# A change to a kernel

A Trainium2 kernel in raw Bass. Each change is traced through the code before it is run; then its result is given, and at the end why.

## The inputs

From the reference program:

~~~python
kernel_name = 'mk_seq_preln_d1_jaxref_r4_102af7'
~~~

The reference program's inputs, by name, type and shape:

~~~text
L0_attn_x: float32 [8, 512, 256]
L0_attn_qkv_w: float32 [768, 256]
L0_attn_out_w: float32 [256, 256]
L0_ffn_w1_w: float32 [1024, 256]
L0_ffn_w1_s: float32 [1024]
L0_ffn_w2_w: float32 [1024, 256]
L0_ffn_w2_s: float32 [1024]
L0_ffn_h1_w: float32 [1024, 1024]
L0_ffn_h1_s: float32 [1024]
L0_ffn_h2_w: float32 [1024, 1024]
L0_ffn_h2_s: float32 [1024]
L0_ffn_w3_w: float32 [256, 1024]
L0_ffn_w3_s: float32 [256]
~~~

## The kernel

This version passes the check below. Parts that the changes do not touch are left out, as marked.

~~~python
import concourse.bass as bass
from concourse import mybir
from contextlib import ExitStack
F32 = mybir.dt.float32
F32R = mybir.dt.float32r
U16 = mybir.dt.uint16
I32 = mybir.dt.int32
ALU = mybir.AluOpType
ACT = mybir.ActivationFunctionType
AX = mybir.AxisListType
P = 128
NB, SEQ, EMB = 8, 512, 256
HEADS, HD = 16, 16
HID = 1024
NT = SEQ // P
NF = EMB // P
NH = HID // P
HPT = P // HD
NGLOB = 4
# ... lines 20 to 22 left out
UH = 4
UNITS = NT * HEADS // UH
GROUPS = HEADS // UH
LATER = UNITS - GROUPS
FAR = UNITS - 2 * GROUPS
KEYS = 2 * P
COLS = KEYS + NGLOB
SM_RING = 4
PARTS = 4
# ... lines 32 to 42 stand in the diff
W_H2 = W_H1 + NH * HID
W_DN = W_H2 + NH * HID
W_COLS = W_DN + NH * EMB
# ... lines 46 to 53 stand in the diff
FFN_TILES = GATED + DEEP
HALVES = 2 * UNITS
B6_USES = 1 + 2 * NT
DOWN_BANKS = (3, 6, 3, 6)
B6_PROJECTED = (2, 4, 6, 8)
def tile_at(n, lag):
    i, rest = divmod(n - lag, GROUPS)
    return i if rest == 0 and 0 <= i < NT else None
def layer_kernel(nc, x, qkvT, outT, ffn_w, ffn_s, s3row, rope, mask, small, out):
    x_v = x.rearrange("b (t p) e -> b p t e", p=P)
    out_v = out.rearrange("b (t p) e -> b t p e", p=P)
    qk_scratch = [nc.dram_tensor(f"qk_scratch{f}", (2, PAIRS // NF, P, SEQ), F32, kind="Internal").ap()
# ... lines 66 to 68 left out
    with ctx:
        def sem(name):
            return ctx.enter_context(nc.semaphore(name))
        base = (nc.sbuf_base + 31) // 32 * 32
        arena_bytes = (nc.sbuf_usable_end - base) // 32 * 32 - 64
        ctx.enter_context(nc.sbuf_tensor("arena", [P, arena_bytes // 4], F32))
        used = [base]
        def sb(name, shape, dt=F32, at=None):
            size = 4
            for n in shape[1:]:
                size *= n
            if at is None:
                at = used[0]
                used[0] = (at + size + 31) // 32 * 32
                assert used[0] <= base + arena_bytes, (name, used[0] - base, arena_bytes)
            return nc.alloc_sbuf_tensor_at(name, shape, dt, offset=at)
        W = sb("W", [P, W_COLS], F32R)
        a_at = used[0]
        a_hi = sb("a_hi", [P, NH, SEQ], F32R)
        a_lo = sb("a_lo", [P, NH, SEQ], F32R)
        b_at = used[0]
# ... lines 90 to 98 stand in the diff
        split_at = used[0]
        x2_hi = sb("x2_hi", [P, NF, SEQ], F32R)
        x2_lo = sb("x2_lo", [P, NF, SEQ], F32R)
        split = sb("split", [P, 4, SEQ], F32R, at=split_at)
        Sm0 = sb("Sm0", [P, GROUPS, UH, P], at=split_at)
        x_in = sb("x_in", [P, NT, EMB])
# ... lines 105 to 116 stand in the diff
        gmin = sb("gmin", [P, 2, HEADS])
        smin = sb("smin", [P, STAT_RING, UH])
        rowsum = sb("rowsum", [P, STAT_RING, UH])
# ... lines 120 to 125 left out
        mv2 = sb("mv2", [P, NT, 2])
        ve2 = sb("ve2", [P, NT])
# ... lines 128 to 134 stand in the diff
        out_w = sb("out_w", [P, NF, EMB])
        scales = sb("scales", [P, 4, NH])
        s3 = sb("s3", [P, EMB])
        cos_sin = sb("cos_sin", [P, 2, SEQ])
        msk = sb("msk", [P, 2, KEYS])
        consts = sb("consts", [P, small.shape[1]])
        at = 0
        ident = consts[:, at:at + P]
# ... lines 143 to 156 stand in the diff
        bank = [ctx.enter_context(nc.psum_tensor(f"bank{i}", [P, 512], F32)) for i in range(8)]
        attn_loaded = sem("attn_loaded")
# ... lines 159 to 175 left out
        cos_done = sem("cos_done")
        sin_done = sem("sin_done")
# ... lines 178 to 183 stand in the diff
        down_scaled = sem("down_scaled")
# ... lines 185 to 191 stand in the diff
        gs_done = sem("gs_done")
        b6_free = sem("b6_free")
# ... lines 194 to 205 left out
        pv_done = sem("pv_done")
        pv_even_kept = sem("pv_even_kept")
        pv_kept = sem("pv_kept")
# ... lines 209 to 224 left out
        def at_round(b, per, n):
            return b * per + n
# ... lines 227 to 229 left out
        def _(sp):
            def load_x(b):
                sp.dma_start(x_in[:, :, :], x_v[b]).then_inc(x_loaded, 16)
            def store_y(b):
                for t in range(NT):
                    sp.wait_ge(y_done, at_round(b, NT, t + 1))
                    sp.dma_start(out_v[b, t], x_res[:, t, :]).then_inc(y_stored, 16)
# ... lines 237 to 258 stand in the diff
                        sp.nop(nofuse=True)
                if t >= 2:
                    sp.wait_ge(s_done, at_round(b, HALVES, 2 * GROUPS * (t - 1)))
# ... lines 262 to 269 left out
            sp.dma_start(consts[:, :], small).then_inc(attn_loaded, 16)
            sp.dma_start(qkv_w[:, :, :], qkvT).then_inc(attn_loaded, 16)
            sp.dma_start(cos_sin[:, :, :], rope).then_inc(attn_loaded, 16)
            sp.dma_start(msk[:, :, :], mask).then_inc(attn_loaded, 16)
            sp.dma_start(out_w[:, :, :], outT).then_inc(attn_loaded, 16)
            sp.dma_start(scales[:, :, :], ffn_s).then_inc(attn_loaded, 16)
            sp.dma_start(s3[:, :], s3row.broadcast_to([P, EMB])).then_inc(attn_loaded, 16)
            def save_weights(n):
                c0, c1 = W_PARTS[n]
# ... lines 279 to 286 stand in the diff
            save_weights(3)
            for n, (c0, c1) in enumerate(W_PARTS):
                sp.wait_ge(scratch_written[n], 16)
                sp.dma_start(W[:, c0:c1].bitcast(F32), w_scratch[:, c0:c1]).then_inc(w_loaded[n], 16)
            sp.wait_ge(low_found, 1)
            sp.dma_start(low_row[0:1, :].rearrange("a (p o) -> a p o", o=1), low_all[:, :])\
                .then_inc(low_moved, 16)
            def one_round(b):
                load_stacks(b, 0)
                load_stacks(b, 1)
# ... lines 297 to 305 stand in the diff
                one_round(b)
                next_x(b)
                prepare(b + 1)
            one_round(NB - 1)
            store_y(NB - 1)
            sp.wait_ge(y_stored, 16 * NT * NB)
        @block.tensor
        def _(pe):
            def ln1_transposes(b):
                for t in range(NT):
                    pe.wait_ge(xn1_done, at_round(b, NT, t + 1))
                    for f in range(NF):
                        mm = nc.tensor.transpose(bank[4 + f][:, t * P:(t + 1) * P],
                                                 xn[:, t, f * P:(f + 1) * P], ident)
                        if t == NT - 1:
                            mm.then_inc(ln1_turned, 1)
            def qk_projection(b):
                pe.wait_ge(xnT_done, at_round(b, NF, NF))
                for n in range(2 * NF):
                    f, kind = n // 2, n % 2
                    col = kind * EMB + f * P
                    for kk in range(NF):
                        mm = nc.tensor.matmul(bank[[6, 7, 4, 5][n]][:, :], qkv_w[:, kk, col:col + P],
                                              featT[:, kk, :], start=(kk == 0), stop=(kk == NF - 1))
                    mm.then_inc(qk_done, 1)
            def v_projection(b):
                for t in range(NT):
                    pe.wait_ge(rot_done, at_round(b, 2 * NF, t + 1))
                    for kk in range(NF):
# ... lines 335 to 343 stand in the diff
                elif t >= 2:
                    pe.wait_ge(y_done, at_round(b, NT, t - 1))
                for kk in range(NH):
                    for part, h in enumerate((a_hi, a_lo)):
# ... lines 348 to 351 left out
                        mm = nc.tensor.matmul(bank[DOWN_BANKS[t]][:, 0:EMB], lhsT, rhs,
                                              start=(kk == 0 and part == 0), stop=(kk == NH - 1 and part == 1))
                mm.then_inc(down_done, 1)
            def out_projection(b, i):
                pe.wait_ge(b6_free, at_round(b, B6_USES, B6_PROJECTED[i] - 1))
                pe.wait_ge(pv_kept, at_round(b, NT, i + 1))
                for f in range(NF):
                    mm = nc.tensor.matmul(bank[6][:, 0:EMB], featT[:, f, i * P:(i + 1) * P], out_w[:, f, :],
                                          start=(f == 0), stop=(f == NF - 1))
                mm.then_inc(o_done, 1)
            def ln2_transposes(b, i):
                pe.wait_ge(b6_free, at_round(b, B6_USES, B6_PROJECTED[i]))
                pe.wait_ge(xn2_done, at_round(b, NT, i + 1))
# ... lines 365 to 375 stand in the diff
                        for f in range(NF):
                            col = (i * NF + f) * HPT * NGLOB
                            mm = nc.tensor.matmul(bank[6][:, col:col + HPT * NGLOB],
                                                  q[:, f, (i + 2) * P:(i + 3) * P],
                                                  Kg[:, f, :, :].rearrange("p h j -> p (h j)"), start=True, stop=True)
                    mm.then_inc(g_done, 1)
                def scores(n):
# ... lines 383 to 386 left out
                    for half in range(2):
# ... lines 388 to 390 left out
                        for c2 in range(2):
                            rows = slice(half * PARTS * HD, (half + 1) * PARTS * HD)
                            pair = g * UH // 2 + c2
                            mm = nc.tensor.matmul(bank[hs % 3][:, c2 * KEYS + lo:(c2 + 1) * KEYS],
                                                  Qs[rows, pair, i % 2, :],
                                                  Ks[rows, pair, i * P + lo - P:(i + 1) * P], start=True, stop=True)
                        mm.then_inc(s_done, 1)
                def transposes(n):
                    i = n // GROUPS
                    pe.wait_ge(norm_done, at_round(b, UNITS, n + 1))
# ... lines 401 to 407 stand in the diff
                    if i == 0:
                        return
                    m = n - GROUPS
                    if m:
                        pe.wait_ge(prev_kept, at_round(b, LATER, m))
                    for c in range(UH):
                        mm = nc.tensor.transpose(bank[4][:, c * P:(c + 1) * P], Sm[:, n % SM_RING, c, 0:P], ident)
                    mm.then_inc(prev_turned, 1)
# ... lines 416 to 423 left out
                def weighted_values(n):
                    i, g = n // GROUPS, n % GROUPS
                    f = g * UH // HPT
                    pe.wait_ge(cur_kept, at_round(b, UNITS, n + 1))
                    if i:
                        pe.wait_ge(prev_kept, at_round(b, LATER, n - GROUPS + 1))
                        if i > 1:
# ... lines 431 to 451 stand in the diff
                    if 0 <= n - T_LAG < UNITS:
                        transposes(n - T_LAG)
                    if 0 <= n - PV_LAG < UNITS:
                        weighted_values(n - PV_LAG)
                    if n == G_STEP:
# ... lines 457 to 464 stand in the diff
                        wait(kk)
# ... lines 466 to 468 left out
                    for part, h in enumerate((h_hi, h_lo)):
                        rhs = h[:, kk, :].bitcast(F32) if general else h[:, kk, :]
                        mm = nc.tensor.matmul(out, lhsT, rhs, start=(kk == 0 and part == 0),
                                              stop=(kk == tiles - 1 and part == 1))
                return mm
            def gated_tile(b, s, general):
# ... lines 475 to 480 stand in the diff
                    pe.wait_ge(b6_free, at_round(b, B6_USES, B6_PROJECTED[NT // 2 * (half + 1) - 1] + 1))
                if s >= 4:
                    pe.wait_ge(ffn_free, at_round(b, FFN_TILES, s - 3))
                for u in range(2):
                    mm = ffn_tile(bank[s % 4][:, u * HALF:(u + 1) * HALF], W_UP + u * NF * HID, HID, m,
# ... lines 486 to 494 stand in the diff
                    gated_tile(b, s, general)
                for layer, (w_at, h_hi, h_lo) in enumerate(((W_H1, a_hi, a_lo), (W_H2, b_hi, b_lo))):
                    for m in range(NH):
                        before = GATED + NH * layer
                        pe.wait_ge(ffn_free, at_round(b, FFN_TILES, before + m - 3))
                        n = layer * NH + m
                        if n == LN1_TILE and not last:
                            ln1_transposes(b + 1)
                        if n == QK_TILE and not last:
                            qk_projection(b + 1)
                        wait = None
                        if m == 0:
                            def wait(kk, before=before):
                                if kk >= NH - 4:
                                    pe.wait_ge(ffn_free, at_round(b, FFN_TILES, before - NH + kk + 1))
                        ffn_tile(bank[m % 4][:, :], w_at, HID, m, h_hi, h_lo, NH, general, wait)\
                            .then_inc(deep_done, 1)
                if not last:
                    v_projection(b + 1)
            pe.wait_ge(attn_loaded, 16 * N_CONST)
# ... lines 515 to 530 stand in the diff
                rounds(True)
# ... lines 532 to 534 left out
        def _(act):
            def keep_xnT(b):
                for f in range(NF):
                    act.wait_ge(ln1_turned, at_round(b, NF, f + 1))
                    nc.scalar.copy(featT[:, f, :], bank[4 + f][:, :]).then_inc(xnT_done, 1)
            def split_hi(b, n):
# ... lines 541 to 564 stand in the diff
                def exponentials(n):
                    i, r = n // GROUPS, n % STAT_RING
                    c0, c1 = (0 if i else P), (COLS if i > 1 else KEYS)
                    act.wait_ge(s_free, at_round(b, HALVES, 2 * n + 2))
                    for c in range(UH):
                        row = unit_scores(n, c0, c1)[:, c, :]
                        ex = nc.scalar.activation(row, row, ACT.Exp, bias=smin[:, r, c:c + 1], scale=-1.0,
                                                  accum_out=rowsum[:, r, c:c + 1])
                    ex.then_inc(exp_done, 1)
                def keep_prev(n):
                    act.wait_ge(prev_turned, at_round(b, LATER, n - GROUPS + 1))
                    act.wait_ge(pv_done, at_round(b, UNITS, n - 1))
                    nc.scalar.copy(PT[:, n % 2, 0, :, :].rearrange("p c q -> p (c q)"), bank[4][:, :])\
                        .then_inc(prev_kept, 1)
                    if n >= 2 * GROUPS:
# ... lines 580 to 587 stand in the diff
                        keep_prev(n - T_LAG)
                    if n < UNITS:
                        exponentials(n)
                    if first and n >= STEPS - CHECKS:
                        check_weights(n - (STEPS - CHECKS))
            def check_weights(n):
                c1 = (n + 1) * CHECK
                part = [c1 <= end for _, end in W_PARTS].index(True)
                act.wait_ge(w_loaded[part], 16)
# ... lines 597 to 600 left out
            def ffn_hidden(b, last):
                def up_hi(s):
                    half, m = s // NH, s % NH
# ... lines 604 to 611 stand in the diff
                        act.wait_ge(mul_done, at_round(b, GATED, s - 1))
                    nc.scalar.activation(silu[:, s % 2, :], bank[s % 4][:, 0:HALF], ACT.Silu,
# ... lines 614 to 620 stand in the diff
                    layer, m = n // NH, n % NH
                    h_hi = (b_hi, a_hi)[layer]
                    ps = bank[m % 4][:, :]
                    s = scales[:, 2 + layer, m:m + 1]
                    if n == LN1_TILE and not last:
                        keep_xnT(b + 1)
                    act.wait_ge(deep_done, at_round(b, DEEP, n + 1))
                    nc.scalar.activation(h_hi[:, m, :], ps, ACT.Gelu, scale=s)
                    nc.scalar.activation(ps, ps, ACT.Gelu, scale=s).then_inc(gelu_done, 1)
                    if n in SPLIT_TILES and not last:
                        split_hi(b + 1, SPLIT_TILES.index(n))
                if not last:
                    keep_v(b + 1)
# ... lines 634 to 646 left out
        def _(dve):
            def ln1_stats(b, t):
                if t == 0:
                    dve.wait_ge(x_loaded, at_round(b, 16, 16))
                nc.vector.bn_stats(bn1[:, t, :], x_in[:, t, :]).then_inc(bn1_done, 1)
                dve.wait_ge(bn1_done, at_round(b, NT, t + 1))
                dve.nop(nofuse=True)
                nc.vector.bn_aggr(mv1[:, t, :], bn1[:, t, :]).then_inc(mv1_done, 1)
            def ln1_apply(b, t):
                dve.wait_ge(rstd1_done, at_round(b, NT, t + 1))
                nc.vector.tensor_scalar(xn[:, t, :], x_in[:, t, :], mv1[:, t, 0:1], rstd1[:, t:t + 1],
                                        ALU.subtract, ALU.mult).then_inc(xn1_done, 1)
            def rope(b, n):
                src = bank[[6, 7, 4, 5][n]]
                dst = (q, k)[n % 2][:, n // 2, :]
# ... lines 662 to 664 left out
                nc.vector.tensor_tensor(dst, src[:, :], cos_sin[:, 0, :], ALU.mult).then_inc(cos_done, 1)
                nc.vector.stream_shuffle(rot[:, n % 2, :], src[:, :], [p ^ 1 for p in range(32)])\
                    .then_inc(rot_done, 1)
            def split_lo(b, n):
                f, kind = n // 2, n % 2
                dve.wait_ge(qkhi_done, at_round(b, 2 * NF, n + 1))
                nc.vector.scalar_tensor_tensor(split[:, 2 * kind + 1, :], (q, k)[kind][:, f, :], SPLIT_SCALE[kind],
                                               split[:, 2 * kind, :].bitcast(F32), ALU.mult, ALU.subtract)\
# ... lines 673 to 683 stand in the diff
                    Kg[:, :, :, :], k[:, :, 0:NGLOB].unsqueeze(2).broadcast_to([P, NF, HPT, NGLOB]),
                    headmask.unsqueeze(1).unsqueeze(3).broadcast_to([P, NF, HPT, NGLOB]), ALU.mult).then_inc(kg_done, 1)
            def finish_y(b, t):
                ps = bank[DOWN_BANKS[t]][:, 0:EMB]
                dve.wait_ge(down_done, at_round(b, NT, t + 1))
# ... lines 689 to 700 stand in the diff
                    dve.wait_ge(y_stored, at_round(b, 16 * NT, 0))
                nc.vector.tensor_tensor(x_res[:, i, :], x_in[:, i, :], bank[6][:, 0:EMB], ALU.add)\
# ... lines 703 to 708 left out
            def ln2_apply(b, i):
                dve.wait_ge(rstd2_done, at_round(b, NT, i + 1))
                nc.vector.tensor_scalar(xn[:, i, :], x_res[:, i, :], mv2[:, i, 0:1], rstd2[:, i:i + 1],
                                        ALU.subtract, ALU.mult).then_inc(xn2_done, 1)
            def keep_x2lo(b, i):
                dve.wait_ge(x2hi_done, at_round(b, NT, i + 1))
                nc.vector.tensor_tensor(
                    x2_lo[:, :, i * P:(i + 1) * P], bank[6][:, 0:EMB].rearrange("p (f q) -> p f q", f=NF),
                    x2_hi[:, :, i * P:(i + 1) * P].bitcast(F32), ALU.subtract).then_inc(b6_free, 1)
            def attention(b, first):
# ... lines 719 to 749 left out
                def inverse_sums(n):
                    r = n % STAT_RING
                    dve.wait_ge(exp_done, at_round(b, UNITS, n + 1))
                    nc.vector.reciprocal(rinv[:, r, :], rowsum[:, r, :]).then_inc(rinv_done, 1)
                def keep_cur(n):
                    dve.wait_ge(cur_turned, at_round(b, UNITS, n + 1))
                    if n >= 2:
                        dve.wait_ge(pv_done, at_round(b, UNITS, n - 1))
                    nc.vector.tensor_copy(PT[:, n % 2, 1, :, :].rearrange("p c q -> p (c q)"), bank[5][:, :])\
                        .then_inc(cur_kept, 1)
# ... lines 760 to 769 stand in the diff
                        keep_cur(n - T_LAG)
# ... lines 771 to 777 left out
            def low_bits():
# ... lines 779 to 781 left out
                nc.vector.tensor_reduce(low_max[:, :], low_row[:, :], AX.X, ALU.max).then_inc(low_found, 1)
                dve.wait_ge(low_found, 2)
                nc.vector.tensor_scalar(low_int[:, :], low_max[:, :], 0.0, None, ALU.is_gt).then_inc(low_ready, 1)
            def ffn_hidden(b, last):
                def up_lo(s):
                    half, m = s // NH, s % NH
                    cols = slice(half * HALF, (half + 1) * HALF)
# ... lines 789 to 796 stand in the diff
                    nc.vector.scalar_tensor_tensor(up, up, scales[:, 1, s % NH:s % NH + 1], silu[:, s % 2, :],
# ... lines 798 to 806 stand in the diff
                    h_hi, h_lo = ((b_hi, b_lo), (a_hi, a_lo))[layer]
                    dve.wait_ge(gelu_done, at_round(b, DEEP, n + 1))
# ... lines 809 to 825 stand in the diff
                ln1_apply(0, t)
            dve.wait_ge(attn_loaded, 16 * N_CONST)
            for n in range(2 * NF):
# ... lines 829 to 836 stand in the diff
                attention(b, False)
                ffn_hidden(b, False)
# ... lines 839 to 843 left out
        def _(pool):
            def rsqrt(b, t, mv, ve, rstd, stats, ve_done, done):
                pool.wait_ge(stats, at_round(b, NT, t + 1))
                pool.nop(nofuse=True)
                nc.gpsimd.tensor_scalar(ve[:, t:t + 1], mv[:, t, 1:2], LN_EPS, None, ALU.add).then_inc(ve_done, 1)
                pool.wait_ge(ve_done, at_round(b, NT, t + 1))
                nc.gpsimd.tensor_tensor(rstd[:, t:t + 1], ve[:, t:t + 1], minus_half, ALU.pow).then_inc(done, 1)
# ... lines 851 to 853 left out
            def rope(b):
                for n in range(2 * NF):
                    dst = (q, k)[n % 2][:, n // 2, :]
                    pool.wait_ge(rot_done, at_round(b, 2 * NF, n + 1))
                    nc.gpsimd.tensor_tensor(rot[:, n % 2, :], rot[:, n % 2, :], cos_sin[:, 1, :], ALU.mult)\
                        .then_inc(sin_done, 1)
# ... lines 860 to 865 stand in the diff
                for n in range(UNITS):
                    i, r = n // GROUPS, n % STAT_RING
                    c0, c1 = (0 if i else P), KEYS
                    pool.wait_ge(rinv_done, at_round(b, UNITS, n + 1))
                    if i > 1:
                        nc.gpsimd.tensor_tensor(
                            Pg[:, n % SM_RING, :].rearrange("p (c j) -> p c j", j=NGLOB),
                            Sm[:, n % SM_RING, :, KEYS:COLS],
                            rinv[:, r, :].unsqueeze(2).broadcast_to([P, UH, NGLOB]), ALU.mult).then_inc(pg_done, 1)
                    rows = unit_scores(n, c0, c1)
                    nc.gpsimd.tensor_tensor(rows, rows, rinv[:, r, :].unsqueeze(2).broadcast_to([P, UH, c1 - c0]),
                                            ALU.mult).then_inc(norm_done, 1)
                    if (t := tile_at(n, RES_LAG - 1)) is not None:
                        ln2(b, t)
# ... lines 880 to 891 stand in the diff
                ** (np.arange(0, HD, 2, dtype=np.float32) / np.float32(HD))).astype(np.float32)
    freqs = np.outer(np.arange(SEQ, dtype=np.float32), inv_freq).astype(np.float32)
# ... lines 894 to 898 left out
def masks(np):
    qi, kj = np.arange(P)[:, None], np.arange(P)[None, :]
    before, own = np.where(kj >= qi, 0.0, FAR_OFF), np.where(kj <= qi, 0.0, FAR_OFF)
    before_1 = np.where((kj >= qi) | (kj < NGLOB), 0.0, FAR_OFF)
# ... lines 903 to 916 stand in the diff
    import concourse.bacc as bacc
# ... lines 918 to 922 left out
    order = (heads[:, None] * HD + np.arange(HD)[None, :]).reshape(-1)
# ... lines 924 to 927 left out
    window, small = masks(np)
# ... lines 929 to 942 left out
~~~

## The check

Each version is built for the chip and then run in the instruction-level simulator with its race detector on. The run must end, and the outputs must be finite and agree with the reference within bounds. A version can fail by a data race, a semaphore race, a deadlock, NaN or inf, wrong values, a read of memory that it has not written, or a refusal by the build. The simulator fills memory that was never written with NaN and refuses most reads of bytes that still belong to an earlier tile.

## Change 1, to the kernel above

~~~diff
--- before.py
+++ after.py
@@ -32,11 +32,11 @@
 PAIRS = HEADS // 2
 SPLIT_SCALE = (-SCALE, 1.0)
 Q_PARTS, K_PARTS = (0, 0, 1, 1), (2, 3, 2, 3)
-SAVES = 2 * PARTS
+SAVES = PARTS
 LOADS = 2 * NF
 STAT_RING = 4
 T_LAG, PV_LAG = 3, 4
-HEADS_LAG, O_LAG, RES_LAG, APPLY_LAG, TURN_LAG, SPLIT_LAG = 8, 9, 10, 11, 12, 13
+HEADS_LAG, O_LAG, RES_LAG, APPLY_LAG, TURN_LAG, SPLIT_LAG = 8, 9, 10, 11, 12, 12
 STEPS = UNITS + PV_LAG
 G_STEP = 2 * GROUPS - 2
 W_UP, W_H1 = 0, 2 * NF * HID
@@ -46,8 +46,8 @@
 W_PARTS = [(W_UP, W_H1), (W_H1, W_H2), (W_H2, W_DN), (W_DN, W_COLS)]
 CHECK = 2048
 CHECKS = W_COLS // CHECK
-STATS_TILE, APPLY_TILE, LN1_TILE, QK_TILE = 0, 1, 5, 6
-SPLIT_TILES = (8, 9, 12, 13)
+STATS_TILE, APPLY_TILE, LN1_TILE, QK_TILE = 0, 2, 5, 6
+SPLIT_TILES = (8, 9, 11, 12)
 HALF = SEQ // 2
 GATED = 2 * NH
 DEEP = 2 * NH
@@ -90,9 +90,9 @@
         b_hi = sb("b_hi", [P, NH, SEQ], F32R)
         b_lo = sb("b_lo", [P, NH, SEQ], F32R)
         Sm = sb("Sm", [P, SM_RING, UH, COLS], at=b_at - SM_RING * UH * COLS * 4)
-        PgT = sb("PgT", [UH * NGLOB, 2, P], at=a_at)
-        junk = sb("junk", [P, CHECK], U16, at=a_at + 2 * P * 4)
-        assert 2 * P * 4 + 2 * CHECK + SM_RING * UH * COLS * 4 <= b_at - a_at
+        PgT = sb("PgT", [UH * NGLOB, 2, P], at=b_at - SM_RING * UH * COLS * 4 - 2 * P * 4)
+        junk = sb("junk", [P, CHECK], U16, at=a_at + NH * SEQ * 2)
+        assert NH * SEQ * 2 + 2 * CHECK + 2 * P * 4 + SM_RING * UH * COLS * 4 <= b_at - a_at
         Ks = sb("Ks", [P, PAIRS, SEQ], F32R, at=b_at)
         Qs = sb("Qs", [P, PAIRS, 2, P], F32R, at=b_at + PAIRS * SEQ * 4)
         PT = sb("PT", [P, 2, 2, UH, P], at=b_at + PAIRS * (SEQ + 2 * P) * 4)
@@ -105,12 +105,14 @@
         x_res = sb("x_res", [P, NT, EMB])
         featT = sb("featT", [P, NF, SEQ])
         q = sb("q", [P, NF, SEQ])
+        k_at = used[0]
         k = sb("k", [P, NF, SEQ])
-        v = sb("v", [P, NT, EMB])
+        v_even = sb("v_even", [P, NT, EMB])
+        v_odd = sb("v_odd", [P, NT, EMB], at=k_at)
         xn = sb("xn", [P, NT, EMB])
         rot = xn[:, :, :].rearrange("p (r t) e -> p r (t e)", r=2)
         silu = xn
-        Vg = sb("Vg", [UH * NGLOB, EMB])
+        Vg = sb("Vg", [UH * NGLOB, 2, EMB])
         Kg = sb("Kg", [P, NF, HPT, NGLOB])
         Pg = sb("Pg", [P, SM_RING, UH * NGLOB])
         Gs = sb("Gs", [P, 2, HEADS, NGLOB])
@@ -128,7 +130,7 @@
         rstd2 = sb("rstd2", [P, NT])
         low_sum = sb("low_sum", [P, CHECKS])
         low_all = sb("low_all", [P, 1])
-        low_row = sb("low_row", [1, P])
+        low_row = sb("low_row", [1, P], at=a_at + NH * SEQ * 2 + 2 * CHECK)
         low_max = sb("low_max", [1, 1])
         low_int = sb("low_int", [1, 1], I32)
         qkv_w = sb("qkv_w", [P, NF, 3 * EMB])
@@ -143,14 +145,12 @@
         at += P
         headmask = consts[:, at:at + HPT]
         at += HPT
-        even_odd = consts[:, at:at + 2]
-        at += 2
         minus_half = consts[:, at:at + 1]
         at += 1
         pick_glob = consts[:, at:at + UH * NGLOB]
         at += UH * NGLOB
-        vg_mask = consts[0:UH * NGLOB, at:at + UH]
-        at += UH
+        vg_mask = consts[0:UH * NGLOB, at:at + 4 * UH].rearrange("p (u c) -> p u c", u=2)
+        at += 4 * UH
         assert at == small.shape[1]
         def unit_scores(n, lo=0, hi=KEYS):
             return Sm[:, n % SM_RING, :, lo:hi] if n >= GROUPS else Sm0[:, n, :, lo - P:hi - P]
@@ -178,6 +178,8 @@
         rope_done = sem("rope_done")
         v_done = sem("v_done")
         v_kept = sem("v_kept")
+        v_zeroed = sem("v_zeroed")
+        v_set = sem("v_set")
         vg_done = sem("vg_done")
         vg_kept = sem("vg_kept")
         down_done = sem("down_done")
@@ -185,7 +187,7 @@
         y_done = sem("y_done")
         qkhi_done = sem("qkhi_done")
         split_done = sem("split_done")
-        split_saved = [sem(f"split_saved{f}") for f in range(NF)]
+        split_saved = [[sem(f"split_saved{f}{kind}") for kind in "qk"] for f in range(NF)]
         stacked = [sem(f"stacked{t}") for t in range(NT)]
         kg_done = sem("kg_done")
         g_done = sem("g_done")
@@ -237,22 +239,25 @@
             def next_x(b):
                 sp.wait_ge(x1_done, at_round(b, NT, NT))
                 load_x(b + 1)
-            def save_split(b, f):
-                sp.wait_ge(split_done, at_round(b, 2 * NF, 2 * f + 2))
+            def save_split(b, f, kind):
+                sp.wait_ge(split_done, at_round(b, 2 * NF, 2 * f + kind + 1))
                 sp.nop(nofuse=True)
-                if not (isinstance(b, int) and b == 0):
+                if f == 0 and kind == 0 and not (isinstance(b, int) and b == 0):
                     for t in range(NT):
                         sp.wait_ge(stacked[t], at_round(b, 16 * LOADS, 0))
                         sp.nop(nofuse=True)
-                for kind, order in enumerate((Q_PARTS, K_PARTS)):
-                    rows = qk_scratch[f][kind].rearrange("s (e a d) c -> a s e d c", e=2, a=PARTS)
-                    for part in range(PARTS):
-                        sp.dma_start(rows[part].rearrange("s e d c -> (s e) d c"),
-                                     split[:, order[part], :].bitcast(F32)).then_inc(split_saved[f], 16)
+                rows = qk_scratch[f][kind].rearrange("s (e a d) c -> a s e d c", e=2, a=PARTS)
+                for part, source in enumerate((Q_PARTS, K_PARTS)[kind]):
+                    sp.dma_start(rows[part].rearrange("s e d c -> (s e) d c"),
+                                 split[:, source, :].bitcast(F32)).then_inc(split_saved[f][kind], 16)
+            def prepare(b):
+                for f in range(NF):
+                    for kind in range(2):
+                        save_split(b, f, kind)
             def load_stacks(b, t):
                 if t == 0:
-                    for f in range(NF):
-                        sp.wait_ge(split_saved[f], at_round(b, 16 * SAVES, 16 * SAVES))
+                    for saved in (saved for kinds in split_saved for saved in kinds):
+                        sp.wait_ge(saved, at_round(b, 16 * SAVES, 16 * SAVES))
                         sp.nop(nofuse=True)
                     if not (isinstance(b, int) and b == 0):
                         sp.wait_ge(deep_done, at_round(b, DEEP, 0))
@@ -279,8 +284,7 @@
                 sp.dma_start(w_scratch[:, c0:c1], ffn_w[:, c0:c1]).then_inc(scratch_written[n], 16)
             save_weights(0)
             save_weights(1)
-            for f in range(NF):
-                save_split(0, f)
+            prepare(0)
             for t in range(NT):
                 load_stacks(0, t)
             save_weights(2)
@@ -297,9 +301,6 @@
                 store_y(b - 1)
                 load_stacks(b, 2)
                 load_stacks(b, 3)
-            def prepare(b):
-                for f in range(NF):
-                    save_split(b, f)
             next_x(0)
             prepare(1)
             with sp.Fori(1, NB - 1) as b:
@@ -335,9 +336,12 @@
                         mm = nc.tensor.matmul(bank[[6, 7, 4, 5][t]][:, 0:EMB], featT[:, kk, t * P:(t + 1) * P],
                                               qkv_w[:, kk, 2 * EMB:3 * EMB], start=(kk == 0), stop=(kk == NF - 1))
                     mm.then_inc(v_done, 1)
-                pe.wait_ge(v_kept, at_round(b, NT, 1))
-                nc.tensor.matmul(bank[6][0:UH * NGLOB, 0:EMB], pick_glob, v[:, 0, :],
-                                 start=True, stop=True).then_inc(vg_done, 1)
+                pe.wait_ge(v_kept, at_round(b, 2 * NT, 2))
+                pe.wait_ge(v_set, 1)
+                for part, v in enumerate((v_even, v_odd)):
+                    mm = nc.tensor.matmul(bank[6][0:UH * NGLOB, 0:EMB], pick_glob, v[:, 0, :],
+                                          start=(part == 0), stop=(part == 1))
+                mm.then_inc(vg_done, 1)
             def down_tile(b, t, general):
                 if t == 0:
                     pe.wait_ge(ffn_free, at_round(b, FFN_TILES, FFN_TILES))
@@ -365,11 +369,10 @@
                 for f in range(NF):
                     mm = nc.tensor.transpose(bank[6][:, f * P:(f + 1) * P], xn[:, i, f * P:(f + 1) * P], ident)
                 mm.then_inc(ln2_turned, 1)
-            def attention(b, general=None):
-                first = general is None
+            def attention(b, first, general=None):
                 def global_scores():
                     pe.wait_ge(kg_done, at_round(b, 1, 1))
-                    pe.wait_ge(vg_kept, at_round(b, 1, 1))
+                    pe.wait_ge(vg_kept, at_round(b, 2, 2))
                     if not first:
                         pe.wait_ge(y_done, at_round(b, NT, 0))
                     for i in range(2):
@@ -401,7 +404,7 @@
                     if n:
                         pe.wait_ge(cur_kept, at_round(b, UNITS, n))
                     else:
-                        pe.wait_ge(v_kept, at_round(b, NT, NT))
+                        pe.wait_ge(v_kept, at_round(b, 2 * NT, 2 * NT))
                     for c in range(UH):
                         mm = nc.tensor.transpose(bank[5][:, c * P:(c + 1) * P], unit_scores(n, P)[:, c, :], ident)
                     mm.then_inc(cur_turned, 1)
@@ -431,21 +434,25 @@
                             pe.wait_ge(glob_kept, at_round(b, FAR, n - 2 * GROUPS + 1))
                         if g == 0:
                             pe.wait_ge(pv_kept, at_round(b, NT, i))
+                    out = bank[7][:, f * P:(f + 1) * P]
+                    v = (v_even, v_odd)[g % 2]
                     for side in ((1, 0) if i else (1,)):
                         for c in range(UH):
                             col = f * P + 32 * c
-                            mm = nc.tensor.matmul(bank[7][32 * c:32 * c + 32, g * P:(g + 1) * P],
-                                                  v[:, i - 1 + side, col:col + 32], PT[:, n % 2, side, c, :],
-                                                  start=(side == 1), stop=(side == (0 if i == 1 else 1) and i < 2),
+                            mm = nc.tensor.matmul(out[32 * c:32 * c + 32, :], v[:, i - 1 + side, col:col + 32],
+                                                  PT[:, n % 2, side, c, :], start=(g % 2 == 0 and side == 1),
+                                                  stop=(g % 2 == 1 and side == (0 if i == 1 else 1) and i < 2),
                                                   skip_group_check=True)
                     if i > 1:
-                        mm = nc.tensor.matmul(bank[7][:, g * P:(g + 1) * P], Vg[:, f * P:(f + 1) * P],
-                                              PgT[:, n % 2, :], start=False, stop=True, skip_group_check=True)
+                        mm = nc.tensor.matmul(out, Vg[:, g % 2, f * P:(f + 1) * P], PgT[:, n % 2, :],
+                                              start=False, stop=(g % 2 == 1), skip_group_check=True)
                     mm.then_inc(pv_done, 1)
-                for n in range(STEPS):
+                def step(n):
+                    if (i := tile_at(n, TURN_LAG)) is not None:
+                        ln2_transposes(b, i)
                     if n < NT and not first:
                         if n == 1:
-                            pe.wait_ge(vg_kept, at_round(b, 1, 1))
+                            pe.wait_ge(vg_kept, at_round(b, 2, 2))
                         down_tile(b - 1, n, general)
                     if n < UNITS:
                         scores(n)
@@ -457,8 +464,7 @@
                         global_scores()
                     if (i := tile_at(n, O_LAG)) is not None:
                         out_projection(b, i)
-                    if (i := tile_at(n, TURN_LAG)) is not None:
-                        ln2_transposes(b, i)
+                return step
             def ffn_tile(out, w_at, width, m, h_hi, h_lo, tiles, general, wait=None):
                 for kk in range(tiles):
                     if wait is not None:
@@ -475,6 +481,7 @@
                 half, m = s // NH, s % NH
                 if s == 0:
                     pe.wait_ge(s_free, at_round(b, HALVES, HALVES))
+                if s == 3:
                     pe.wait_ge(glob_kept, at_round(b, FAR, FAR))
                 if m == 0:
                     pe.wait_ge(x2hi_done, at_round(b, NT, NT // 2 * (half + 1)))
@@ -486,9 +493,10 @@
                                   x2_hi[:, :, half * HALF:(half + 1) * HALF],
                                   x2_lo[:, :, half * HALF:(half + 1) * HALF], NF, general)
                 mm.then_inc(gated_done, 1)
-            def ffn_hidden(b, general, last):
-                between = {0: lambda: ln2_transposes(b, NT - 2), 2: lambda: out_projection(b, NT - 1),
-                           6: lambda: ln2_transposes(b, NT - 1)}
+            def ffn_hidden(b, general, last, step):
+                between = {1: lambda: step(STEPS - 2),
+                           2: lambda: (step(STEPS - 1), ln2_transposes(b, NT - 2)),
+                           3: lambda: out_projection(b, NT - 1), 7: lambda: ln2_transposes(b, NT - 1)}
                 for s in range(GATED):
                     if s in between:
                         between[s]()
@@ -515,16 +523,21 @@
             ln1_transposes(0)
             qk_projection(0)
             v_projection(0)
-            attention(0)
+            step = attention(0, True)
+            for n in range(STEPS - 2):
+                step(n)
             pe.wait_ge(low_ready, 1)
             low_bits = pe.value_load(low_int[0:1, 0:1], min_val=0, max_val=1)
             def rounds(general):
-                ffn_hidden(0, general, False)
+                def one_round(b, last=False):
+                    step = attention(b, False, general)
+                    for n in range(STEPS - 2):
+                        step(n)
+                    ffn_hidden(b, general, last, step)
+                ffn_hidden(0, general, False, attention(0, True))
                 with pe.Fori(1, NB - 1) as b:
-                    attention(b, general)
-                    ffn_hidden(b, general, False)
-                attention(NB - 1, general)
-                ffn_hidden(NB - 1, general, True)
+                    one_round(b)
+                one_round(NB - 1, last=True)
                 for t in range(NT):
                     down_tile(NB - 1, t, general)
             with pe.If(low_bits):
@@ -541,24 +554,24 @@
                 f, kind = n // 2, n % 2
                 act.wait_ge(rope_done, at_round(b, 2 * NF, n + 1))
                 if f:
-                    act.wait_ge(split_saved[0], at_round(b, 16 * SAVES, 16 * SAVES))
+                    act.wait_ge(split_saved[0][kind], at_round(b, 16 * SAVES, 16 * SAVES))
                 elif not (isinstance(b, int) and b == 0):
-                    act.wait_ge(split_saved[1], at_round(b, 16 * SAVES, 0))
+                    act.wait_ge(split_saved[1][kind], at_round(b, 16 * SAVES, 0))
                 nc.scalar.activation(split[:, 2 * kind, :], (q, k)[kind][:, f, :], ACT.Copy,
                                      scale=SPLIT_SCALE[kind]).then_inc(qkhi_done, 1)
             def keep_v(b):
                 for t in range(NT):
                     act.wait_ge(v_done, at_round(b, NT, t + 1))
-                    nc.scalar.copy(v[:, t, :], bank[[6, 7, 4, 5][t]][:, 0:EMB]).then_inc(v_kept, 1)
-            def keep_even_heads(b, i):
-                act.wait_ge(pv_done, at_round(b, UNITS, GROUPS * (i + 1)))
-                nc.scalar.activation(featT[:, :, i * P:(i + 1) * P],
-                                     bank[7][:, :].rearrange("p (f s q) -> p f s q", f=NF, s=2)[:, :, 0, :],
-                                     ACT.Copy, scale=even_odd[:, 0:1]).then_inc(pv_even_kept, 1)
+                    if t == 0:
+                        act.wait_ge(v_zeroed, b + 1)
+                    for unit, v in enumerate((v_even, v_odd)):
+                        half = lambda tile: tile.rearrange("p (c u d) -> p c u d", u=2, d=HD)[:, :, unit, :]
+                        nc.scalar.copy(half(v[:, t, :]), half(bank[[6, 7, 4, 5][t]][:, 0:EMB])).then_inc(v_kept, 1)
             def keep_x2hi(b, i):
                 act.wait_ge(ln2_turned, at_round(b, NT, i + 1))
                 if i == 0:
-                    act.wait_ge(split_saved[1], at_round(b, 16 * SAVES, 16 * SAVES))
+                    for saved in split_saved[1]:
+                        act.wait_ge(saved, at_round(b, 16 * SAVES, 16 * SAVES))
                 nc.scalar.copy(x2_hi[:, :, i * P:(i + 1) * P],
                                bank[6][:, 0:EMB].rearrange("p (f q) -> p f q", f=NF)).then_inc(x2hi_done, 1)
             def attention(b, first):
@@ -580,8 +593,6 @@
                         act.wait_ge(glob_turned, at_round(b, FAR, n - 2 * GROUPS + 1))
                         nc.scalar.copy(PgT[:, n % 2, :], bank[3][0:UH * NGLOB, 0:P]).then_inc(glob_kept, 1)
                 for n in range(STEPS):
-                    if (i := tile_at(n, HEADS_LAG)) is not None:
-                        keep_even_heads(b, i)
                     if (i := tile_at(n, SPLIT_LAG)) is not None:
                         keep_x2hi(b, i)
                     if GROUPS <= n - T_LAG < UNITS:
@@ -604,8 +615,6 @@
                     act.wait_ge(mul_done, at_round(b, GATED, s + 1))
                     nc.scalar.copy(a_hi[:, m, half * HALF:(half + 1) * HALF], bank[s % 4][:, HALF:SEQ])\
                         .then_inc(uphi_done, 1)
-                keep_even_heads(b, NT - 1)
-                keep_x2hi(b, NT - 2)
                 for s in range(GATED):
                     act.wait_ge(gated_done, at_round(b, GATED, s + 1))
                     if s >= 2:
@@ -614,7 +623,9 @@
                                          scale=scales[:, 0, s % NH:s % NH + 1]).then_inc(silu_done, 1)
                     if s:
                         up_hi(s - 1)
-                    if s == 5:
+                    if s == 1:
+                        keep_x2hi(b, NT - 2)
+                    if s == 6:
                         keep_x2hi(b, NT - 1)
                 up_hi(GATED - 1)
                 for n in range(DEEP):
@@ -673,11 +684,12 @@
                     .then_inc(split_done, 1)
             def keep_vg(b):
                 dve.wait_ge(vg_done, at_round(b, 1, 1))
-                nc.vector.tensor_tensor(
-                    Vg[:, :].rearrange("p (f c d) -> p f c d", f=NF, c=UH),
-                    bank[6][0:UH * NGLOB, 0:EMB].rearrange("p (f c d) -> p f c d", f=NF, c=UH),
-                    vg_mask.unsqueeze(1).unsqueeze(3).broadcast_to([UH * NGLOB, NF, UH, P // UH]), ALU.mult)\
-                    .then_inc(vg_kept, 1)
+                for unit in range(2):
+                    nc.vector.tensor_tensor(
+                        Vg[:, unit, :].rearrange("p (f c d) -> p f c d", f=NF, d=HD),
+                        bank[6][0:UH * NGLOB, 0:EMB].rearrange("p (f c d) -> p f c d", f=NF, d=HD),
+                        vg_mask[:, unit, :].unsqueeze(1).unsqueeze(3).broadcast_to([UH * NGLOB, NF, 2 * UH, HD]),
+                        ALU.mult).then_inc(vg_kept, 1)
             def global_keys(b):
                 dve.wait_ge(rope_done, at_round(b, 2 * NF, 2 * NF))
                 nc.vector.tensor_tensor(
@@ -689,12 +701,10 @@
                 nc.vector.tensor_tensor(ps, ps, s3[:, :], ALU.mult).then_inc(down_scaled, 1)
                 dve.wait_ge(down_scaled, at_round(b, NT, t + 1))
                 nc.vector.tensor_tensor(x_res[:, t, :], x_res[:, t, :], ps, ALU.add).then_inc(y_done, 1)
-            def keep_odd_heads(b, i):
-                dve.wait_ge(pv_even_kept, at_round(b, NT, i + 1))
-                dst = featT[:, :, i * P:(i + 1) * P]
-                nc.vector.scalar_tensor_tensor(
-                    dst, bank[7][:, :].rearrange("p (f s q) -> p f s q", f=NF, s=2)[:, :, 1, :],
-                    even_odd[:, 1:2], dst, ALU.mult, ALU.add).then_inc(pv_kept, 1)
+            def keep_heads(b, i):
+                dve.wait_ge(pv_done, at_round(b, UNITS, GROUPS * (i + 1)))
+                nc.vector.tensor_copy(featT[:, :, i * P:(i + 1) * P],
+                                      bank[7][:, 0:EMB].rearrange("p (f q) -> p f q", f=NF)).then_inc(pv_kept, 1)
             def residual(b, i):
                 dve.wait_ge(o_done, at_round(b, NT, i + 1))
                 if i == 0 and not (isinstance(b, int) and b == 0):
@@ -760,10 +770,10 @@
                 for n in range(STEPS):
                     if n < NT and not first:
                         finish_y(b - 1, n)
+                    if (i := tile_at(n, HEADS_LAG)) is not None:
+                        keep_heads(b, i)
                     if n < UNITS:
                         masked_min(n)
-                    if (i := tile_at(n, HEADS_LAG)) is not None:
-                        keep_odd_heads(b, i)
                     if 0 <= n - 1 < UNITS:
                         inverse_sums(n - 1)
                     if 0 <= n - T_LAG < UNITS:
@@ -789,8 +799,6 @@
                     dve.wait_ge(uphi_done, at_round(b, GATED, s + 1))
                     nc.vector.tensor_tensor(a_lo[:, m, cols], bank[s % 4][:, HALF:SEQ],
                                             a_hi[:, m, cols].bitcast(F32), ALU.subtract).then_inc(ffn_free, 1)
-                keep_odd_heads(b, NT - 1)
-                keep_x2lo(b, NT - 2)
                 for s in range(GATED):
                     up = bank[s % 4][:, HALF:SEQ]
                     dve.wait_ge(silu_done, at_round(b, GATED, s + 1))
@@ -798,9 +806,10 @@
                                                    ALU.mult, ALU.mult).then_inc(mul_done, 1)
                     if s:
                         up_lo(s - 1)
-                    for at, stage in ((1, residual), (3, ln2_apply), (5, keep_x2lo)):
+                    for at, stage, t in ((1, keep_heads, NT - 1), (1, keep_x2lo, NT - 2), (2, residual, NT - 1),
+                                         (4, ln2_apply, NT - 1), (6, keep_x2lo, NT - 1)):
                         if s == at:
-                            stage(b, NT - 1)
+                            stage(b, t)
                 up_lo(GATED - 1)
                 for n in range(DEEP):
                     layer, m = n // NH, n % NH
@@ -809,17 +818,19 @@
                     nc.vector.tensor_tensor(h_lo[:, m, :], bank[m % 4][:, :], h_hi[:, m, :].bitcast(F32),
                                             ALU.subtract).then_inc(ffn_free, 1)
                     if not last:
-                        if STATS_TILE <= n < STATS_TILE + NT:
-                            ln1_stats(b + 1, n - STATS_TILE)
-                        if APPLY_TILE <= n < APPLY_TILE + NT:
-                            ln1_apply(b + 1, n - APPLY_TILE)
+                        for t in range(NT):
+                            if n == STATS_TILE + t // 2:
+                                ln1_stats(b + 1, t)
+                            if n == APPLY_TILE + t // 2:
+                                ln1_apply(b + 1, t)
                         if QK_TILE <= n < QK_TILE + 2 * NF:
                             rope(b + 1, n - QK_TILE)
                         if n in SPLIT_TILES:
                             split_lo(b + 1, SPLIT_TILES.index(n))
+                        if n == SPLIT_TILES[-1]:
+                            global_keys(b + 1)
                 if not last:
                     keep_vg(b + 1)
-                    global_keys(b + 1)
             for t in range(NT):
                 ln1_stats(0, t)
             for t in range(NT):
@@ -829,8 +840,8 @@
                 rope(0, n)
             for n in range(2 * NF):
                 split_lo(0, n)
+            global_keys(0)
             keep_vg(0)
-            global_keys(0)
             attention(0, True)
             ffn_hidden(0, False)
             with dve.Fori(1, NB - 1) as b:
@@ -860,6 +871,13 @@
                     pool.wait_ge(sin_done, at_round(b, 2 * NF, n + 1))
                     pool.wait_ge(cos_done, at_round(b, 2 * NF, n + 1))
                     nc.gpsimd.tensor_tensor(dst, dst, rot[:, n % 2, :], ALU.add).then_inc(rope_done, 1)
+            def zero_v(b):
+                pool.wait_ge(split_done, at_round(b, 2 * NF, 2 * NF))
+                pool.nop(nofuse=True)
+                pool.wait_ge(kg_done, b + 1)
+                pool.nop(nofuse=True)
+                nc.gpsimd.memset(v_odd[:, :, :].rearrange("p t (c u d) -> p (t c) u d", u=2, d=HD)[:, :, 0, :], 0.0)\
+                    .then_inc(v_zeroed, 1)
             def ln2(b, t):
                 rsqrt(b, t, mv2, ve2, rstd2, mv2_done, ve2_done, rstd2_done)
             def attention(b):
@@ -880,12 +898,16 @@
                 for t in (NT - 2, NT - 1):
                     ln2(b, t)
             pool.wait_ge(attn_loaded, 16 * N_CONST)
+            nc.gpsimd.memset(v_even[:, :, :].rearrange("p t (c u d) -> p (t c) u d", u=2, d=HD)[:, :, 1, :], 0.0)\
+                .then_inc(v_set, 1)
             ln1(0)
             rope(0)
+            zero_v(0)
             attention(0)
             with pool.Fori(1, NB) as b:
                 ln1(b)
                 rope(b)
+                zero_v(b)
                 attention(b)
 def rope_tables(np):
     inv_freq = (np.float32(1.0) / np.float32(10000.0)
@@ -903,14 +925,14 @@
     window = np.stack([np.concatenate([before, own], 1), np.concatenate([before_1, own], 1)], 1).astype(np.float32)
     rows = np.arange(P)
     headmask = np.where(rows[:, None] // HD == np.arange(HPT)[None, :], -SCALE, 0.0).astype(np.float32)
-    even_odd = np.stack([(rows // HD) % 2 == 0, (rows // HD) % 2 == 1], 1).astype(np.float32)
     minus_half = np.full((P, 1), -0.5, np.float32)
     pick = np.zeros((P, UH * NGLOB), np.float32)
     pick[:NGLOB] = np.tile(np.eye(NGLOB, dtype=np.float32), (1, UH))
-    vg = np.zeros((P, UH), np.float32)
-    vg[:UH * NGLOB] = np.arange(UH * NGLOB)[:, None] // NGLOB == np.arange(UH)[None, :]
-    small = np.concatenate([np.eye(P, dtype=np.float32), headmask, even_odd,
-                            minus_half, pick, vg], 1).astype(np.float32)
+    vg = np.zeros((P, 2, UH, 2), np.float32)
+    for unit in range(2):
+        vg[:UH * NGLOB, unit, :, unit] = np.arange(UH * NGLOB)[:, None] // NGLOB == np.arange(UH)[None, :]
+    small = np.concatenate([np.eye(P, dtype=np.float32), headmask,
+                            minus_half, pick, vg.reshape(P, -1)], 1).astype(np.float32)
     return np.ascontiguousarray(window), np.ascontiguousarray(small)
 def kernel(**inputs):
     import numpy as np
~~~

### Trace

1. The hunks in diff order.
- Constants: SAVES becomes 4, SPLIT_LAG 12, APPLY_TILE 2, SPLIT_TILES (8, 9, 11, 12).
- Arena: PgT, junk and low_row move inside a_hi/a_lo.
- v becomes v_even plus v_odd, with v_odd laid over k; Vg gains a unit axis.
- consts lose even_odd and vg_mask widens.
- Semaphores: v_zeroed and v_set are new, and split_saved is per kind.
- SP: save_split runs per kind.
- PE: Vg accumulates from two matmuls, weighted_values packs bank 7 into columns 0:256, and attention returns step. Steps 18 and 19 move into ffn_hidden, after the low_ready wait. The glob_kept wait moves to s == 3.
- ACT: keep_even_heads goes, and keep_v makes two copies per tile.
- DVE: keep_heads, keep_vg, the stage table and the global_keys position change.
- Pool: the v_even memset and zero_v are added.
- Host: the masks are rebuilt.

2. Arena. a_hi is 8*512*4 = 16384 bytes, and so is a_lo. Sm is 4*4*260*4 = 16640 bytes and starts at a_at+16128. PgT takes 15104..16128, junk 8192..12288, low_row 12288..12800. None of these overlap. The assert sums 8192+4096+1024+16640 = 29952, within 32768.

3. v_odd over k. Can the memset hit k while it is still read? zero_v waits for `split_done` at 4 and `kg_done` at b+1. The first covers the last split_lo read, and each split_lo follows its qkhi_done, so the ACT reads are covered too. global_keys is covered by the second. keep_v waits for v_zeroed before its first write, and PE waits for v_kept. In the next round rope writes k behind qk_projection, which PE issues after its last weighted_values; TensorE matmuls complete in program order. The overlay is ordered.

4. v_even. The odd halves are zeroed once, before v_set, and ACT writes only the even halves. PE waits for `v_set` at 1 before reading. Every byte read has a writer.

5. Bank 7 accumulation. f = g*4//8 gives 0,0,1,1. With g = 0, side 1 has start=True in each of four quadrants. g = 1 has start=False everywhere, so it adds onto set bits. The zeroed halves of v_even and v_odd make the sum place each head correctly. g = 2 starts again and clears the bits of the whole bank in each quadrant. The Trainium skill's PSUM page says that bits are cleared and not data, and columns 0:128 are complete by then. keep_heads waits for pv_done 4(i+1), and the next tile waits for pv_kept i. The values hold.

6. Vg. v_kept at 2 means that both copies of tile 0 are done, so bank 6 is free for the pair of matmuls. keep_vg increments vg_kept twice, and both PE waits ask for at_round(b, 2, 2). The counts agree.

7. split_saved. Each [f][kind] receives 4 DMAs, so 64 per round, equal to 16*SAVES. load_stacks waits for all four semaphores, and split_hi waits for the one of its own kind. Consistent.

8. Mid-round order. At PE step 12, ln2_transposes(0) needs xn2_done 1, from DVE step 11. That needs Pool ln2(0), after mv2 from DVE step 10, which needs o_done from PE step 9. No edge reaches forward to PE step 12. ACT keep_x2hi(0) at step 12 needs only the top of PE step 12. This chain runs.

9. The first round on PE. The new lines are `step = attention(0, True)`, `for n in range(STEPS - 2): step(n)`, then `pe.wait_ge(low_ready, 1)`. UNITS = 4*16//4 = 16 and STEPS = 20, so PE issues steps 0 to 17. step(17) runs transposes(14) and weighted_values(13). transposes(15) belongs to step(18), which is now called from `between[1]` in ffn_hidden, inside rounds(), behind the low_ready wait and the value_load. Does anything leading to low_ready need step(18)?

10. ACT in that round. W_COLS = 4096 + 8192 + 8192 + 2048 = 22528, so CHECKS = 11 and STEPS - CHECKS = 9. Checks 0..10 run at n = 9..19. At n = 17, keep_prev(14) waits for prev_turned 11, which PE step 17 supplies, and check 8 runs. At n = 18, n - T_LAG = 15, and `keep_prev(n - T_LAG)` comes ahead of check_weights. It waits for `prev_turned` at 15 - 4 + 1 = 12. The increments come one per transposes(4..15), and the twelfth is transposes(15) in step(18). ACT stops there, with checks 9 and 10 still unissued behind it on its own stream.

11. What low_ready needs. low_ready is incremented by low_bits on DVE, after low_max, after low_row, which SP moves from low_all once low_found is 1. low_all is formed from low_sum, one column per check, 11 columns. The lines forming low_all and the place of the low_bits call are left out. A maximum over the whole of low_sum needs columns 9 and 10; anything less would read unwritten bytes.

12. DVE gives a second cycle if low_bits follows its step loop. keep_cur(15) at n = 18 waits for cur_turned 16, and PE has issued only 15 transposes (units 0..14). DVE would then stop before low_bits as well. If low_bits sits inside the loop, step 10's ACT cycle still stands.

13. Could another place issue transposes(15) before the wait? `attention(0, True)` is called a second time as the argument of ffn_hidden(0, ...), but it only returns a closure and lies inside rounds(). Before the change attention(0) ran all 20 steps ahead of the wait, so ACT and DVE were released. Now nothing releases them.

14. Remaining places. Bank 3 is first reused by gated tile s = 3, which now waits for glob_kept; scores use banks 0 to 2, guarded by s_free at s = 0. silu writes only xn tiles 0 and 1, already transposed, while ln2 of tiles 2 and 3 uses the others. For later rounds no low_ready wait exists, so the deferral at s = 1 and 2 is sound: ACT reaches its ffn part only after step(18), which PE issues after gated tile 0.

15. Weighing. The data paths of the new v layout close. The first-round wait forms a cycle on every schedule: PE waits for low_ready, low_ready for checks 9 and 10, those checks for keep_prev(15), and keep_prev(15) for PE step 18. The only reservation is the unseen body that gathers low_sum. The forecast is a hang in round 0.

Verdict before the run: it deadlocks (chance of passing: 5 in 100).

### Result

The version deadlocked.

~~~text
DeadlockException: Deadlock detected!
simulate(): machine quiescent with 5 timeline(s) still parked — deadlock:
  Core 0: DVE waits for PE, PE waits for DVE.
  The program has branches, so an instruction said to be still to come may never run.
  Core 0: DVE is stuck at I-7800 (EventSemaphore, just before kernel.py:768): cur_turned (Sem156) is 15 and must be >= 16. PE I-889 (Matmult, kernel.py:409) would add 1, but comes 17 instructions after I-863, where PE is stuck; 65 more instructions would add to it.
  Core 0: PE is stuck at I-863 (TensorLoad, kernel.py:530): low_ready (Sem114) is 0 and must be >= 1. DVE I-7816 (TensorScalarPtr, kernel.py:794) would add 1, but comes 9 instructions after I-7800, where DVE is stuck.
  Core 0: PL is stuck at I-9111 (EventSemaphore, just before kernel.py:859): mv2_done (Sem168) is 2 and must be >= 3. DVE I-7808 (BNStatsAggregate, kernel.py:718) would add 1, but comes 5 instructions after I-7800, where DVE is stuck; 9 more instructions would add to it.
  Core 0: SP is stuck at I-176 (DMACopy, kernel.py:296): low_found (Sem113) is 0 and must be >= 1. DVE I-7812 (TensorReduce, kernel.py:790) would add 1, but comes 7 instructions after I-7800, where DVE is stuck; 1 more instruction would add to it.
  Core 0: ACT is stuck at I-6601 (EventSemaphore, just before kernel.py:590): prev_turned (Sem157) is 11 and must be >= 12. PE I-894 (Matmult, kernel.py:417) would add 1, but comes 21 instructions after I-863, where PE is stuck; 49 more instructions would add to it.
~~~

## Trying a fix

Steps 9, 10 and 12 found this fault. PE waits at line 530 with `low_ready` 0; DVE holds `cur_turned` at 15 of 16 ahead of its `low_ready` increment, and ACT holds `prev_turned` at 11 of 12. Round 0 must finish its PE steps before the wait.

~~~diff
--- before.py
+++ after.py
@@ -525,5 +525,5 @@
             v_projection(0)
             step = attention(0, True)
-            for n in range(STEPS - 2):
+            for n in range(STEPS):
                 step(n)
             pe.wait_ge(low_ready, 1)
@@ -535,5 +535,5 @@
                         step(n)
                     ffn_hidden(b, general, last, step)
-                ffn_hidden(0, general, False, attention(0, True))
+                ffn_hidden(0, general, False, lambda n: None)
                 with pe.Fori(1, NB - 1) as b:
                     one_round(b)
~~~

Steps 18 and 19 of round 0 now precede the `low_ready` wait, so `cur_turned` reaches 16 and `prev_turned` 12. The no-op keeps them from being issued twice, while `ln2_transposes(0, NT - 2)` stays at s = 2. Later rounds keep the deferral. Their `glob_kept`, `pv_kept` and `b6_free` waits recount as satisfiable. The remaining risk is a race or wrong value in the new v overlay or arena, which the hang hid. Chance of passing: 85 in 100.

The patched version passed the check.

The run confirms the cure in the simulator; the patched version was not run on a chip. Round 0 gives up the deferral of steps 18 and 19; later rounds keep it. The cause's "Round 0 must finish its PE steps before the wait" is too strong: the printed waits need `transposes(15)` in step 18, while step 19 adds `weighted_values(15)`, first awaited in `ffn_hidden`. Deferring step 19 alone was not tried.

## Why change 1 failed

The rule comes from the code and the message: a wait must not stand ahead, on its own stream, of work that its increment depends on. Before the change `attention(0)` issued every step ahead of the `low_ready` wait, which protected these lines. A chip would very likely hang too (not run): the Trainium skill's PSUM page calls the ScalarE and VectorE queues strict FIFO, and the wait stands ahead of the matmuls that `transposes(15)` issues.

The trace in hindsight. The verdict before the run was right. Step 9 decided it by placing `transposes(15)` behind the `low_ready` wait; the counts of steps 10 and 12 hold. Step 11 rested on left-out lines when it took `low_all` to be formed from all 11 columns. Step 15 led with that ACT chain, while the message names the DVE and PE cycle, which step 12 held only conditionally. The result settles that condition: `low_found` and `low_ready` are raised after I-7800 on DVE. It does not show whether the ACT chain alone would also close a cycle.

To carry over. When the last steps of a software pipeline are moved into a later phase, check every wait that stood between the two phases, in the first round above all: no increment it needs may depend on another engine that is waiting for a moved step.
